# A change to a kernel

A Trainium2 kernel in raw Bass. Each change is traced through the code before it is run; then its result is given, and at the end why.

## The inputs

From the reference program:

~~~python
kernel_name = 'mk_conv_preact_d4_conv_nchw512_r2_b0df36'
~~~

The reference program's inputs, by name, type and shape:

~~~text
x: float32 [2, 256, 32, 32]
L0_conv_dw_w: float32 [256, 1, 3, 3]
L0_conv_dw_b: float32 [256]
L0_conv_ln_g: float32 [256]
L0_conv_ln_b: float32 [256]
L0_conv_off_w: float32 [256, 288]
L0_conv_off_b: float32 [288]
L0_conv_mask_w: float32 [256, 144]
L0_conv_mask_b: float32 [144]
L0_conv_in_w: float32 [256, 256]
L0_conv_in_b: float32 [256]
L0_conv_out_w: float32 [256, 256]
L0_conv_out_b: float32 [256]
L1_conv_w_pw1: float32 [512, 256]
L1_conv_w_pw2: float32 [256, 512]
L1_conv_star_scale: float32 [1]
L1_conv_star_bias: float32 [1]
L1_conv_rw_fc1_w: float32 [128, 256, 1, 1]
L1_conv_rw_fc1_b: float32 [128]
L1_conv_rw_conv_w: float32 [128, 128, 1, 1]
L1_conv_rw_conv_b: float32 [128]
L1_conv_rw_fc2_w: float32 [2048, 128, 1, 1]
L1_conv_rw_fc2_b: float32 [2048]
L1_conv_sp_fc1_w: float32 [128, 256, 3, 3]
L1_conv_sp_fc1_b: float32 [128]
L1_conv_sp_fc2_w: float32 [2048, 128, 3, 3]
L1_conv_sp_fc2_b: float32 [2048]
L1_conv_complex_weights: float32 [32, 17, 4, 2]
L1_conv_spatial_weights: float32 [32, 32, 4]
L2_conv_w_qkv: float32 [768, 256]
L2_conv_w_dw: float32 [768, 1, 5, 5]
L2_conv_w_pw: float32 [768, 8, 1, 1]
L2_conv_w_proj: float32 [256, 512]
L2_conv_bn_gamma: float32 [256]
L2_conv_bn_beta: float32 [256]
L2_conv_bn_mean: float32 [256]
L2_conv_bn_var: float32 [256]
L3_conv_dw_w: float32 [256, 1, 3, 3]
L3_conv_dw_b: float32 [256]
L3_conv_bn1_g: float32 [256]
L3_conv_bn1_b: float32 [256]
L3_conv_bn1_m: float32 [256]
L3_conv_bn1_v: float32 [256]
L3_conv_pw_w: float32 [256, 256, 1, 1]
L3_conv_pw_b: float32 [256]
L3_conv_bn2_g: float32 [256]
L3_conv_bn2_b: float32 [256]
L3_conv_bn2_m: float32 [256]
L3_conv_bn2_v: float32 [256]
~~~

## The kernel

This version passes the check below. Parts that the changes do not touch are left out, as marked.

~~~python
from contextlib import ExitStack
import numpy as np
import concourse.bass as bass
from concourse import mybir
F32 = mybir.dt.float32
I32 = mybir.dt.int32
BF16 = mybir.dt.bfloat16
ALU = mybir.AluOpType
ACT = mybir.ActivationFunctionType
AX = mybir.AxisListType
B, C, H, W = 2, 256, 32, 32
PIX = H * W
P = 128
HALVES = C // P
COLS = B * PIX
# ... lines 16 to 18 left out
CHUNKS = COLS // BANK
G, K2 = 16, 9
XX = W // 2
NOM = 3 * G * K2
GH = G // HALVES
CG = C // G
XG = XX * GH
NPT = K2 * XG
ND = 5
# ... lines 28 to 52 left out
DW_ACC = {(0, 0): 4, (1, 0): 0, (1, 1): 2}
# ... lines 54 to 56 left out
PSUM_WEIGHTS = 16
POOL_IN_FIRST_HALF = (19, 21, 24)
# ... lines 59 to 63 left out
    def add(self, ins):
        ins.then_inc(self.sem, 1)
        self.n += 1
        return self.n
# ... lines 68 to 72 left out
def channel_columns():
    names, at = {}, 0
    for name, width in (("dw0_w", 18), ("dw0_b", 2), ("ln_g", 2), ("ln_b", 2), ("out_b", 2),
# ... lines 76 to 78 left out
        names[name] = (at, at + width)
        at += width
    return names, at
def mixer_kernel(nc, x_in, out, w, xpad_dram, general_dram):
    cv_at, cv_n = channel_columns()
    with ExitStack() as ctx:
# ... lines 85 to 87 left out
        arena = ctx.enter_context(nc.sbuf_tensor("arena", [P, arena_words], F32))
        psum = ctx.enter_context(nc.psum_tensor("psum", [P, 8, BANK], F32))
        def words(at, n):
            assert at + n <= arena_words, (at, n)
            return arena[:, at:at + n]
# ... lines 93 to 96 left out
        X = take(HALVES * COLS).rearrange("p (h b q) -> p h b q", h=HALVES, b=B)
        Z = take(HALVES * B * HP * HP).rearrange("p (i y x) -> p i y x", y=HP, x=HP)
        z_base = HALVES * COLS
# ... lines 100 to 126 left out
        s_gn_sd, s_gn_coef, s_z = sem("gn_sd"), sem("gn_coef"), sem("z_padded_written")
        s_zc = sem("z_unpadded_written")
        s_zb = sem("z_border_zero")
        s_x_new = sem("x_updated")
        s_dve, s_pool = sem("dve_steps"), sem("pool_steps")
        s_out = sem("output_stored")
        o = L
        inw = words(o, 512).rearrange("p (k c) -> p k c", k=2); o += 512
        omw = words(o, 2 * NOM).rearrange("p (k c) -> p k c", k=2); o += 2 * NOM
        outw = words(o, 512).rearrange("p (k c) -> p k c", k=2); o += 512
        inb = words(o, C); o += C
        omb = words(o, NOM); o += NOM
        XSc = words(o, (XX + 4) * C).rearrange("p (x c) -> p x c", c=C); o += (XX + 4) * C
        XSd = words(o, 4 * (XX + 4) * P).rearrange("p (d x c) -> p d x c", d=4, c=P); o += 4 * (XX + 4) * P
        r1 = o; o += 2 * HALVES * COLS
        Zc = words(o, HALVES * COLS).rearrange("p (i q) -> p i q", q=PIX)
        OM = words(o, XX * NOM).rearrange("p (x o) -> p x o", o=NOM); o += XX * NOM
        mask = words(o, 2 * NPT).rearrange("p (h k g) -> p h k g", h=2, k=K2); o += 2 * NPT
# ... lines 145 to 151 stand in the diff
        dw_tmp = [words(wd_at + PIX * j, PIX) for j in range(3)]
        tap0 = words(wd_at + 3 * PIX, 9 * P).rearrange("p (a m) -> p a m", a=9)
        s_taps, s_dwt, s_dwb = sem("dw_tap_matrices"), sem("dw_by_tensor"), sem("dw_bias_added")
        s_dwp, s_dwa = sem("dw_tap_products"), sem("dw_tap_products_added")
        g1cm = words(r1, HALVES * COLS).rearrange("p (h x q) -> p h x q", h=HALVES, x=XX)
        hats = words(r1, 6 * NPT).rearrange("p (a k g) -> p a k g", a=6, k=K2)
        wk = [words(r1 + 6 * NPT, NPT), mask[:, 0].rearrange("p k g -> p (k g)")]
# ... lines 159 to 170 stand in the diff
        s_shz = sem("shift_border_zero")
        s_x1 = sem("x1_ready")
        s_lnv, s_lnsd = sem("ln_var"), sem("ln_sd")
        s_x1t, s_x1n = sem("x1_turned"), sem("x1_normalised")
        s_back, s_g1 = sem("x1n_turned_back"), sem("gelu_done")
        s_om, s_ome = sem("offset_mask_ready"), sem("offset_mask_evacuated")
        s_lgs, s_exp = sem("mask_logits_shifted"), sem("mask_exp")
        s_amax = sem("offset_amax")
        s_habs, s_mask, s_general = sem("hat_values"), sem("mask_ready"), sem("general_path_done")
        s_hat = [sem(f"hats_ready_{hf}") for hf in range(2)]
        s_wd = [sem(f"displacement_weights_{hf}") for hf in range(2)]
        s_pd, s_pp = sem("product_by_dve"), sem("product_by_pool")
        s_acc = sem("product_accumulated")
        s_outT, s_op, s_halo = sem("sampled_evacuated"), sem("out_projected"), sem("halo_columns")
        s_gen, s_gstep = sem("general_dma"), sem("general_step")
        o = L
        fc1w = words(o, 2 * P).rearrange("p (k c) -> p k c", k=2); o += 2 * P
        convw = words(o, P); o += P
# ... lines 189 to 204 left out
        sr_act = words(o, COLS); o += COLS
        Zc1 = words(o, HALVES * COLS).rearrange("p (i q) -> p i q", q=PIX)
# ... lines 207 to 237 left out
        ya = [words(z_base + 512 * j, 512) for j in range(2)]
        yb = [words(z_base + 1024 + 512 * j, 512) for j in range(2)]
        y_w = [words(z_base + 2048 + 512 * j, 512) for j in range(2)]
        spec = [at.rearrange("p (a c) -> p a c", a=2) for at in
                (words(z_base + 3072, 1024), words(z_base + 4096, 1024), sr_act[:, 0:1024], sr_act[:, 1024:2048],
# ... lines 243 to 245 left out
        Zc2 = words(z_base, HALVES * COLS).rearrange("p (i q) -> p i q", q=PIX)
        spare_tmp = words(z_base + HALVES * COLS, 1024)
        rden = words(z_base + HALVES * COLS, BANK)
        qkvw = words(o, 2 * 768).rearrange("p (k c) -> p k c", k=2)
        num_s = [words(at, BANK) for at in (o, o + BANK)]; o += 1536
        num_s1 = num_s + [words(z_base + BANK * j, BANK) for j in range(6)]
        pwm = words(o, QKV_TILES * HALF).rearrange("p (t m) -> p t m", t=QKV_TILES); o += QKV_TILES * HALF
        EARLY_MATRICES, LATE_MATRIX = [0, 2, 4, 1, 5], 3
        pwt_at = {LATE_MATRIX: z_base + 3 * PIX}
# ... lines 255 to 267 left out
        flat = [words(o + COLS * t, COLS) for t in range(QKV_TILES)]; o += QKV_TILES * COLS
        tile_pad = B * QROW * QROW
        local = [words(o, COLS), flat[0], words(o + COLS, COLS), flat[1], words(o + 2 * COLS, COLS),
                 words(padq_at, COLS)]; o += 3 * COLS
        att = [flat[2], flat[3], words(padq_at + 2 * tile_pad, COLS), words(padq_at + 3 * tile_pad, COLS)]
# ... lines 273 to 303 left out
        early_tmp = [local[2][:, 0:PIX], local[2][:, PIX:COLS], spare_tmp]
# ... lines 305 to 312 left out
        def filter_tap(eng, t, b, a):
            wt = col("dw2_w", t * K5 + a)
            if a == TENSOR_TAPS[t]:
                return eng.tensor_scalar(filter_acc, tap_view(t, a, b), wt, None, ALU.mult)
# ... lines 317 to 319 left out
            return eng.scalar_tensor_tensor(dst, tap_view(t, a, b), wt, filter_acc, ALU.mult, ALU.add)
# ... lines 321 to 323 left out
        h3 = words(o, HALVES * COLS).rearrange("p (i q) -> p i q", q=PIX); o += HALVES * COLS
        o3 = words(o, HALVES * COLS).rearrange("p (i q) -> p i q", q=PIX); o += HALVES * COLS
        pk = small[:, 424:440].rearrange("p (a i) -> p a i", a=4)
        tap3_tmp = [words(o + 1024 * j, 1024) for j in range(2)]; o += 2048
        s_w3, s_dw3, s_h3 = sem("l3_weights_loaded"), sem("l3_dw_by_dve"), sem("l3_hidden")
        L0_PRODUCTS = 9
        s_kept, s_pw3, s_o3 = sem("l3_pruned"), sem("l3_pointwise"), sem("l3_result")
        acc3 = psum[:, 6:8, :].rearrange("p t (y x) -> p (t y) x", x=W)
        def tap3_view(i, tap):
            dy, dx = divmod(tap, 3)
            return Z[:, i, PAD - 1 + dy:PAD - 1 + dy + H, PAD - 1 + dx:PAD - 1 + dx + W]
        def filter3(eng, i, tap):
            dst = h3[:, i, :].rearrange("p (y x) -> p y x", y=H)
            wt = col("dw3_w", i // 2 * 9 + tap)
            if tap == 0:
                return eng.tensor_scalar(acc3, tap3_view(i, tap), wt, None, ALU.mult)
            if i == 3:
                return eng.scalar_tensor_tensor(dst, tap3_view(i, tap), wt, dst, ALU.mult, ALU.add)
            return eng.scalar_tensor_tensor(dst if tap == 8 else acc3, tap3_view(i, tap), wt, acc3, ALU.mult, ALU.add)
        ORDER = [2, 1, 3, 0, 4]
# ... lines 344 to 365 stand in the diff
            src = XSc[:, i:i + XX, hf * P:(hf + 1) * P] if j == 2 else XSd[:, j - (j > 2), i:i + XX, :]
# ... lines 367 to 385 stand in the diff
            dy, dx = divmod(tap, 3)
            return Z[:, 2 * k + b, PAD - 1 + dy:PAD - 1 + dy + H, PAD - 1 + dx:PAD - 1 + dx + W]
        def dw_sum(k, b):
            at = DW_ACC[k, b]
            return psum[:, at:at + 2, :].rearrange("p t (y x) -> p (t y) x", x=W)
        gen_x, gen_y, gen_hy, gen_w = (words(wd_at + NPT * j, NPT).rearrange("p (k g) -> p k g", k=K2) for j in range(4))
        gen_src, gen_acc = prods[0], prods[1]
        gen_tmp = gen_src[:, 0:NPT].rearrange("p (k g) -> p k g", k=K2)
        gen_dy, gen_dx = small[:, 440:441], small[:, 441:442]
        def restart(pool):
            pool.dma_reset(range(s_gen.num, s_gen.num + 1))
            pool.sem_clear(s_gen)
        def hat(me, g, out_, at, centre):
            me.link(g.tensor_scalar(out_, at, centre, None, ALU.subtract))
            me.link(g.tensor_scalar(gen_tmp, out_, 0.0, None, ALU.max))
            me.link(g.tensor_scalar(out_, out_, 0.0, None, ALU.min))
            me.link(g.tensor_tensor(out_, out_, gen_tmp, ALU.subtract))
            me.link(g.tensor_scalar(out_, out_, 1.0, 0.0, ALU.add, ALU.max))
        def general_path(pool, g, any_beyond):
            with pool.If(any_beyond > 0):
# ... lines 406 to 408 left out
                blank = xpad_dram.rearrange("b y x c -> (b y x c)").rearrange("(n p q) -> n p q", p=P, q=XX * P)
                for n in range(blank.shape[0]):
                    g.dma_start(blank[n], gen_acc).then_inc(s_gen, 16)
                    pool.wait_ge(s_gen, 16 * (n + 1))
                for b in range(B):
                    for s_ in range(2):
                        rows = XSc[b * 64 + s_:(b + 1) * 64:2, PAD:PAD + XX, :]
                        g.dma_start(xpad_dram[b, REACH:REACH + H, REACH + XX * s_:REACH + XX * (s_ + 1), :], rows).then_inc(s_gen, 16)
                        pool.wait_ge(s_gen, 16 * (blank.shape[0] + 1 + 2 * b + s_))
                restart(pool)
                pool.sem_clear(s_gstep)
                offs = OM[:, :, 0:2 * G * K2].rearrange("p x (h g k a) -> p h a k x g", h=2, g=GH, k=K2)
                for hf in range(HALVES):
                    me = Steps(pool, s_gstep)
                    for k in range(K2):
                        for a_, dst in ((0, gen_x), (1, gen_y)):
                            shift = float((k // 3, k % 3)[a_] - 1)
                            me.add(g.tensor_scalar(dst[:, k].rearrange("p (x g) -> p x g", g=GH), offs[:, hf, a_, k], shift, None, ALU.add))
# ... lines 427 to 429 left out
                    with pool.Fori(0, 2 * REACH) as i:
# ... lines 431 to 436 left out
                        with pool.Fori(0, 2 * REACH) as j:
# ... lines 438 to 443 left out
                            for b in range(B):
                                for s_ in range(2):
                                    src = xpad_dram[b, bass.ds(i, H), bass.ds(j + XX * s_, XX), hf * P:(hf + 1) * P]
# ... lines 447 to 449 left out
                            weight = gen_w[:, 0].rearrange("p (x g) -> p x g", g=GH).unsqueeze(3).to_broadcast([P, XX, GH, CG])
                            term = gen_src.rearrange("p (x g c) -> p x g c", g=GH, c=CG)
                            me.link(g.tensor_tensor(term, term, weight, ALU.mult))
# ... lines 453 to 458 left out
        def add_general(pool, g, any_beyond, n):
            with pool.If(any_beyond > 0):
                g.dma_start(prods[n % NB], general_dram[plan[n][0]], accum_op=ALU.add).then_inc(s_gen, 16)
# ... lines 462 to 465 left out
        def _(sp):
# ... lines 467 to 472 left out
            sp.dma_start(head_mask, w["head_mask"]).then_inc(s_const, 16)
            sp.dma_start(small[:, 96:103], w["small_consts"]).then_inc(s_const, 16)
            sp.dma_start(inw, w["in_w"].rearrange("(k p) c -> p k c", p=P)).then_inc(s_w0, 16)
            sp.dma_start(inb, w["in_b"].partition_broadcast(P)).then_inc(s_w0, 16)
            sp.dma_start(omw[:, :, 0:2 * G * K2], w["off_w"].rearrange("(k p) c -> p k c", p=P)).then_inc(s_w0, 16)
            sp.dma_start(omw[:, :, 2 * G * K2:], w["mask_w"].rearrange("(k p) c -> p k c", p=P)).then_inc(s_w0, 16)
            sp.dma_start(omb[:, 0:2 * G * K2], w["off_b"].partition_broadcast(P)).then_inc(s_w0, 16)
            sp.dma_start(omb[:, 2 * G * K2:], w["mask_b"].partition_broadcast(P)).then_inc(s_w0, 16)
            sp.dma_start(outw, w["out_w"].rearrange("(k p) c -> p k c", p=P)).then_inc(s_w0, 16)
            sp.wait_ge(s_xpe, 8)
            sp.wait_ge(s_shz, 2)
            sp.dma_start(XSc[1::2, 0:PAD], XSc[0::2, XX:XX + PAD]).then_inc(s_halo, 16)
            sp.dma_start(XSc[0::2, PAD + XX:], XSc[1::2, PAD:2 * PAD]).then_inc(s_halo, 16)
            sp.wait_ge(s_halo, 32)
            for hf in range(HALVES):
                for a, j in enumerate(ORDER[1:]):
                    if hf:
                        sp.wait_ge(s_acc, ND * (a + 2))
# ... lines 491 to 497 stand in the diff
            sp.dma_start(convw, w["conv_w"]).then_inc(s_w1, 16)
            sp.dma_start(dft, w["dft"]).then_inc(s_w1, 16)
            sp.dma_start(craw, w["spectra"]).then_inc(s_craw, 16)
            sp.dma_start(ccoef, w["spectra_coef"]).then_inc(s_craw, 16)
            sp.dma_start(sp1w, w["sp1_w"].rearrange("(k p) t c -> p k t c", p=P)).then_inc(s_w1b, 16)
            sp.dma_start(spw, w["spatial_w"]).then_inc(s_w1b, 16)
            sp.dma_start(fc2b.rearrange("p f n -> p (f n)"), w["fc2_b"]).then_inc(s_w1b, 16)
            sp.dma_start(pw2w, w["pw2_w"].rearrange("(k p) c -> p k c", p=P)).then_inc(s_w1b, 16)
            for c in range(3):
                sp.dma_start(chunk_at[c], w["fc2_w"][c]).then_inc(s_str[c], 16)
            for b in range(B):
                for t in range(WT):
                    sp.wait_ge(s_f1e, WT * b + t + 1)
                    sp.dma_start(w["bounce"][0, b, :, t, :], U[b][:, t, :]).then_inc(s_uo[b], 16)
            for b in range(B):
                sp.wait_ge(s_uo[b], 16 * WT)
                if b == 0:
# ... lines 515 to 538 left out
            for n, i in enumerate((0, 2, 1, 3)):
# ... lines 540 to 544 left out
        def _(pe):
# ... lines 546 to 561 left out
            for n in range(8):
# ... lines 563 to 566 left out
                for u in range(2):
                    for k in range(HALVES):
                        lhs = Zc[:, 2 * k:2 * k + 2, :].rearrange("p b q -> p (b q)")[:, 2 * n + u::XX]
# ... lines 570 to 572 left out
            for t in range(8):
# ... lines 574 to 577 left out
                for u in range(2):
                    for k in range(HALVES):
                        m = pe.transpose(psum[:, t, u * C + k * P:u * C + (k + 1) * P],
                                         x1cm[:, k, 2 * t + u::XX], ident)
                m.then_inc(s_x1t, 1)
            for t in range(8):
                q, k = divmod(t, 2)
                pe.wait_ge(s_x1n, 4 * (q + 1))
                for u in range(4):
                    m = pe.transpose(psum[:, t, u * P:(u + 1) * P], x1n[:, 4 * q + u, k * P:(k + 1) * P], ident)
                m.then_inc(s_back, 1)
            for t in range(XX):
                pe.wait_ge(s_g1, max(2 * (t // 4 + 1), t % 8 + 1))
                if t >= 8:
                    pe.wait_ge(s_ome, t - 7)
                for k in range(HALVES):
                    m = pe.matmul(psum[:, t % 8, 0:NOM], g1cm[:, k, t, :], omw[:, k], start=(k == 0), stop=(k == 1))
                m.then_inc(s_om, 1)
            pe.wait_ge(s_ome, XX)
            opened = set()
            for n in range(9):
                ky, kx = divmod(n, 3)
# ... lines 600 to 606 stand in the diff
                m.then_inc(s_wka, 1)
            pe.wait_ge(s_wd[0], 1)
            for n, (hf, j, i) in enumerate(plan):
                first, last = n % (ND * ND) == 0, n % (ND * ND) == ND * ND - 1
                if by_pool[n]:
                    pe.wait_ge(s_pp, upto_pool[n])
                else:
                    pe.wait_ge(s_pd, upto_dve[n])
                for xx in range(XX):
                    m = pe.matmul(psum[:, 4 * hf + xx // 4, xx % 4 * P:(xx % 4 + 1) * P], prods[n % NB][:, xx * P:(xx + 1) * P],
                                  ident, start=(first and xx % 4 == 0), stop=last, is_transpose=True, skip_group_check=True)
                m.then_inc(s_acc, 1)
            pe.wait_ge(s_outT, 8)
            for t in range(8):
                mh, q = divmod(t, 4)
                for k in range(HALVES):
                    m = pe.matmul(psum[:, t, :], outw[:, k, mh * P:(mh + 1) * P],
                                  outT[:, k, 4 * q:4 * q + 4, :], start=(k == 0), stop=(k == 1))
# ... lines 625 to 629 left out
            for c in range(CHUNKS):
                for k in range(HALVES):
# ... lines 632 to 636 left out
            for i in range(TILES + 3):
                if i < TILES:
# ... lines 639 to 643 left out
                    for k in range(HALVES):
# ... lines 645 to 664 left out
            for c in range(CHUNKS):
                b, yh = divmod(c, 2)
                for k in range(HALVES):
# ... lines 668 to 732 left out
            for i in range(TILES + 1):
                if 2 <= i < TILES:
                    spatial_weight(i)
                if i >= 1:
# ... lines 737 to 751 left out
                    if n % 4 == 3:
                        pe.wait_ge(s_o1e, n + 1)
                        pe.wait_ge(s_i2e, TILES)
                        for mh in range(HALVES):
# ... lines 756 to 766 left out
            for i in range(QKV_TILES * CHUNKS):
# ... lines 768 to 771 left out
                for k in range(HALVES):
# ... lines 773 to 807 left out
            def numerator(src, queries, s_):
# ... lines 809 to 812 left out
                elif src == 0:
# ... lines 814 to 818 left out
            def spread(src, s_):
# ... lines 820 to 825 left out
                elif src:
# ... lines 827 to 829 left out
            def local_set(i):
                n = next(n for n in range(len(Y_UNITS)) if i < sets_before[n + 1])
                (t, b), tap = Y_UNITS[n], i - sets_before[n]
                if tap == 0:
                    pe.wait_ge(s_pwm, (EARLY_MATRICES + [LATE_MATRIX]).index(t) + 1)
                    if n >= 2:
                        pe.wait_ge(s_yqe, n - 1)
                    elif n == 1:
# ... lines 838 to 845 left out
            def local_rest(n):
# ... lines 847 to 849 left out
                else:
                    pe.wait_ge(s_dwd, 2 * DVE_TILES.index(t) + b + 1)
# ... lines 852 to 885 left out
            def project(c, ks):
                for mh in range(HALVES):
# ... lines 888 to 919 left out
            for b in range(B):
                pe.wait_ge(s_kept, 2 * (b + 1))
                for mh in range(HALVES):
                    for c in range(2):
                        for k in range(HALVES):
# ... lines 925 to 928 left out
        def _(dve):
# ... lines 930 to 983 left out
            def evacuate_xproj(n):
                dve.wait_ge(s_xp, n + 1)
                v.tensor_tensor(XSc[:, PAD + 2 * n:PAD + 2 * n + 2, :], psum[:, XPROJ_BANKS[n % 4], :].rearrange("p (x c) -> p x c", c=C),
                                inb.unsqueeze(1).to_broadcast([P, 2, C]), ALU.add).then_inc(s_xpe, 1)
            after_first = 0
            for k, b in DW_ORDER:
                for tap in range(PE_TAPS.get((k, b), 0), 9):
                    if (k, b) != DW_ORDER[0] and tap == PE_TAPS[k, b]:
                        dve.wait_ge(s_dwb, b + 1)
                    elif tap:
# ... lines 994 to 1014 left out
            for t in range(XX):
# ... lines 1016 to 1018 left out
            for t in range(XX):
# ... lines 1020 to 1026 left out
            for t in range(XX):
                v.tensor_scalar(x1n[:, t, :], tiles[:, t, :], ln_rs[:, t:t + 1], ln_nb[:, t:t + 1],
                                ALU.mult, ALU.add).then_inc(s_x1n, 1)
            logits = OM[:, :, 2 * G * K2:].rearrange("p x (h g k) -> p h x g k", h=2, k=K2)
            for part in range(2):
                xs = slice(8 * part, 8 * part + 8)
                for t in range(8 * part, 8 * part + 8):
                    dve.wait_ge(s_om, t + 1)
                    v.tensor_tensor(OM[:, t, :], psum[:, t % 8, 0:NOM], omb, ALU.add).then_inc(s_ome, 1)
                dve.wait_ge(s_ome, 8 * (part + 1))
                me.add(v.tensor_reduce(amax_part[:, part:part + 1], OM[:, xs, 0:2 * G * K2], AX.XY, ALU.max, apply_absolute_value=True))
                for hf in range(2):
                    n = me.add(v.tensor_reduce(sm_t[:, hf].rearrange("p (x g) -> p x g", g=GH)[:, xs], logits[:, hf, xs], AX.X, ALU.max))
# ... lines 1040 to 1042 left out
                for hf in range(2):
                    v.tensor_tensor(mask_x[:, hf, :, xs], logits[:, hf, xs].rearrange("p x g k -> p k x g"),
                                    sm_t[:, hf].rearrange("p (x g) -> p x g", g=GH)[:, xs].unsqueeze(1).to_broadcast([P, K2, 8, GH]),
                                    ALU.subtract).then_inc(s_lgs, 1)
            for hf in range(2):
# ... lines 1048 to 1050 left out
                v.tensor_tensor(mask[:, hf], mask[:, hf], sm_t[:, hf].unsqueeze(1).to_broadcast([P, K2, XG]), ALU.mult).then_inc(s_mask, 1)
# ... lines 1052 to 1054 left out
            for ky in range(3):
                n = me.add(v.scalar_tensor_tensor(hats[:, 3 + ky], hats[:, 3 + ky], within, mask[:, 0], ALU.mult, ALU.mult))
            me.upto(n)
            for n in range(9):
                ky, kx = divmod(n, 3)
                if n >= 2:
                    dve.wait_ge(s_wka, n - 1)
                v.tensor_tensor(wk[n % 2], hats[:, 3 + ky].rearrange("p k g -> p (k g)"),
                                hats[:, kx].rearrange("p k g -> p (k g)"), ALU.mult).then_inc(s_wk, 1)
            dve.wait_ge(s_wka, 9)
            for n in range(len(plan)):
                if not by_pool[n]:
                    await_product_inputs(dve, n)
                    product(v, n).then_inc(s_pd, 1)
            for t in range(8):
# ... lines 1070 to 1074 left out
                xv = X[:, mh].rearrange("p b (r x) -> p x (b r)", x=XX)[:, 4 * q:4 * q + 4, :]
# ... lines 1076 to 1097 left out
            for c in range(CHUNKS):
# ... lines 1099 to 1101 left out
                for dx, (lo, hi) in enumerate(span):
                    n = me.add(v.tensor_reduce(rsums[:, dx, b, rows], hidden[:, b, rows, lo:hi], AX.X, ALU.add))
            me.upto(n)
            for dy, (lo, hi) in enumerate(span):
                n = me.add(v.tensor_reduce(means[:, 1 + 3 * dy:4 + 3 * dy, 2:4], rsums[:, :, :, lo:hi], AX.X, ALU.add))
# ... lines 1107 to 1114 left out
            v.tensor_tensor(logits1, logits1, lg_max.unsqueeze(1).to_broadcast([P, NF, 16]), ALU.subtract).then_inc(s_rl, 1)
# ... lines 1116 to 1118 left out
            me.link(v.tensor_tensor(logits1, logits1, lg_rec.unsqueeze(1).to_broadcast([P, NF, 16]), ALU.mult))
# ... lines 1120 to 1123 left out
            for g_, j in enumerate(ROUTE_PART):
# ... lines 1125 to 1137 left out
            def update_x1(m):
                b, q = divmod(m, 2)
                for mh in range(HALVES):
# ... lines 1141 to 1155 left out
            def mask_products(src):
                for b in range(B):
                    dve.wait_ge(s_vk, src * TILES + WT * (b + 1) if src else TILES)
                    v.tensor_tensor(vkm[:, src, b], vk_sum(src, b).rearrange("p (g m) -> p g m", g=2),
                                    head_mask.unsqueeze(1).to_broadcast([P, 2, P]), ALU.mult).then_inc(s_vkm, 1)
# ... lines 1161 to 1175 left out
            for t in DVE_TILES:
                for b in range(B):
                    dve.wait_ge(s_qp, CHUNKS * Q_ORDER.index(t) + 2 * (b + 1))
                    for tap in range(TENSOR_TAPS[t], K5):
                        if tap > TENSOR_TAPS[t]:
                            me.upto(tap_n)
                        elif (t, b) != (DVE_TILES[0], 0):
                            dve.wait_ge(s_dwd, 2 * DVE_TILES.index(t) + b)
# ... lines 1184 to 1202 left out
            for j in range(5):
# ... lines 1204 to 1210 left out
                if j >= 1:
                    b, q = divmod(j - 1, 2)
                    for mh in range(HALVES):
# ... lines 1214 to 1221 left out
            def keep_flags(a_, i, data, thresh):
                me.link(v.tensor_reduce(pk[:, 2 * a_, i:i + 1], data, AX.X, ALU.max))
                me.link(v.tensor_scalar(pk[:, 2 * a_ + 1, i:i + 1], pk[:, 2 * a_, i:i + 1], thresh, None, ALU.is_ge))
                return pk[:, 2 * a_ + 1, i:i + 1]
            def keep_hidden(a_, i):
                dve.wait_ge(s_h3, a_ + 1)
                keep = keep_flags(0, i, h3[:, i, :], DW_THRESH)
                v.tensor_scalar(h3[:, i, :], h3[:, i, :], keep, None, ALU.mult).then_inc(s_kept, 1)
            for i in (0, 1):
                for tap in range(9):
                    if tap:
                        me.upto(tap_n)
                    elif i:
# ... lines 1235 to 1248 left out
            for a_, i in enumerate((0, 2, 1, 3)):
                dve.wait_ge(s_o3, a_ + 1)
# ... lines 1251 to 1254 left out
        def _(act):
# ... lines 1256 to 1279 left out
            for tap in range(max(PE_TAPS.values())):
                ins = a.activation(tap0[:, tap, :], ident, ACT.Copy, scale=col("dw0_w", 9 + tap))
# ... lines 1282 to 1285 left out
            def tap_product(tap):
# ... lines 1287 to 1291 left out
                else:
                    ins = a.activation(dst, tap_image(0, 1, tap), ACT.Copy, scale=col("dw0_w", tap))
                ins.then_inc(s_dwp, 1)
            def add_bias(n):
                act.wait_ge(s_dwt, n + 1)
                at = psum[:, 2 * n:2 * n + 2, :].rearrange("p t q -> p (t q)")
                a.activation(at, at, ACT.Identity, bias=col("dw0_b", 1)).then_inc(s_dwb, 1)
# ... lines 1299 to 1321 left out
            def exponentials(part):
                for hf in range(2):
                    act.wait_ge(s_lgs, 2 * part + hf + 1)
                    at = mask_x[:, hf, :, 8 * part:8 * part + 8]
                    a.activation(at, at, ACT.Exp).then_inc(s_exp, 1)
            offs = OM[:, :, 0:2 * G * K2].rearrange("p x (h g k a) -> p h a k x g", h=2, g=GH, k=K2)
            def hat_values(dst, at):
                at_dst = [dst[:, k].rearrange("p k (x g) -> p k x g", g=GH) for k in range(3)]
                a.activation(at_dst[1], at, ACT.Abs)
                a.activation(at_dst[0], at, ACT.Relu, scale=-1.0)
                a.activation(at_dst[2], at, ACT.Relu).then_inc(s_habs, 1)
            exponentials(0)
            act.wait_ge(s_om, XX)
            act.wait_ge(s_ome, XX)
            hat_values(hats[:, 0:3], offs[:, 0, 0])
            exponentials(1)
            hat_values(hats[:, 3:6], offs[:, 0, 1])
            for ax in range(2):
                act.wait_ge(s_habs, ax + 1)
                ins = a.activation(hats[:, 3 * ax + 1], hats[:, 3 * ax + 1], ACT.Identity, scale=-1.0, bias=hat_shift[:, 0:1])
            ins.then_inc(s_hat[0], 1)
            act.wait_ge(s_general, 1)
            offs1_x = wk1.rearrange("p (k x g) -> p k x g", k=K2, g=GH)
            a.activation(offs1_x, offs[:, 1, 0], ACT.Copy).then_inc(s_habs, 1)
            hat_values(hats1_y, offs[:, 1, 1])
            act.wait_ge(s_habs, 4)
            act.wait_ge(s_lgs, 4)
            act.wait_ge(s_amax, 1)
            hat_values(hats1_x, offs1_x)
            for ax, h_ in enumerate((hats1_y, hats1_x)):
                act.wait_ge(s_habs, ax + 4)
                ins = a.activation(h_[:, 1], h_[:, 1], ACT.Identity, scale=-1.0, bias=hat_shift[:, 0:1])
# ... lines 1354 to 1369 stand in the diff
                a.activation(sr_act[:, c * BANK:(c + 1) * BANK], psum[:, c, :], ACT.Relu, bias=col("fc1_b")).then_inc(s_fc1r, 1)
            for c in range(CHUNKS):
                act.wait_ge(s_cv, c + 1)
                a.activation(sr_act[:, c * BANK:(c + 1) * BANK], psum[:, 4 + c, :], ACT.Relu, bias=col("conv_b"),
                             accum_out=racc[:, c:c + 1]).then_inc(s_cvr, 1)
            for i in range(TILES + 4):
                if i < TILES:
                    act.wait_ge(s_pw1, i + 1)
                    a.activation(xp[:, i, :], psum[:, i % 4, :], ACT.Relu).then_inc(s_pw1r, 1)
                if i >= 4:
                    n = i - 4
                    b, t = divmod(n, WT)
                    act.wait_ge(s_f1, n + 1)
                    if n == 0:
                        act.wait_ge(s_cwe, 1)
                    a.activation(U[b][:, t, :], psum[:, 4 + n % 4, :], ACT.Copy).then_inc(s_f1e, 1)
            for c in range(CHUNKS):
                act.wait_ge(s_sp, c + 1)
# ... lines 1388 to 1390 left out
            def copy_spectrum(i):
# ... lines 1392 to 1395 left out
                elif i == 2:
                    act.wait_ge(s_u, 1)
                a.activation(spec[i % NS], psum[:, 2 * (i % 2):2 * (i % 2) + 2, :], ACT.Copy).then_inc(s_f2e, 1)
# ... lines 1399 to 1401 left out
            a.activation(lg_rows, psum[:, 4, :], ACT.Copy).then_inc(s_lgc, 1)
# ... lines 1403 to 1408 left out
            a.activation(route[:, 0:2, :], psum[0:PARTS * NF, 4:6, :], ACT.Copy).then_inc(s_rtc, 1)
            for i in range(TILES + 2):
                if i + NS < TILES:
                    copy_spectrum(i + NS)
                if i >= 2:
# ... lines 1414 to 1419 left out
                    a.activation(U[b][:, t, :], psum[:, 6 + n % 2, :], ACT.Copy).then_inc(s_i2e, 1)
            for n in range(TILES):
# ... lines 1422 to 1425 left out
                a.activation(OT[b][:, :, t, :], psum[:, 2 + n % 2, :].rearrange("p (k j) -> p k j", k=KM), ACT.Copy).then_inc(s_o1e, 1)
            group_norm(2, Zc2)
            made = [0]
            def tap_products(count):
                for n in range(made[0], min(count, len(pool_taps))):
                    t, tap, b = pool_taps[n]
                    act.wait_ge(s_qp, CHUNKS * (Q_ORDER.index(t) + 1))
                    if n >= 3:
                        act.wait_ge(s_ta, n - 2)
                    a.activation(tap_tmp(n).rearrange("p (y x) -> p y x", y=H), tap_view(t, tap, b), ACT.Copy,
# ... lines 1436 to 1438 left out
            for i in range(QKV_TILES * CHUNKS):
# ... lines 1440 to 1442 left out
                a.activation(padq[:, t, b, 2 + 16 * yh:18 + 16 * yh, 2:2 + W], psum[:, i % 4, :].rearrange("p (y x) -> p y x", y=16),
                             ACT.Copy).then_inc(s_qp, 1)
                dst = flat[t][:, c * BANK:(c + 1) * BANK]
                if t in (1, 3):
                    a.activation(dst, psum[:, i % 4, :], ACT.Copy).then_inc(s_qf, 1)
                elif t in (0, 2):
# ... lines 1449 to 1453 left out
            def copy_turned(src, made):
                for i in range(TILES):
# ... lines 1456 to 1459 left out
                    a.activation(turned[n % 2], psum[:, 4 + n % 2, :], ACT.Copy).then_inc(s_trc, 1)
                    if src == 0:
                        tap_products(made + i)
            def copy_numerators(src, which=range(8)):
                for s_ in which:
# ... lines 1465 to 1468 left out
                    a.activation((num_s1[s_] if src else num_s[s_ % 2]), psum[:, num_bank(n), :], ACT.Copy).then_inc(s_ns, 1)
            def copy_local(n):
                t, b = Y_UNITS[n]
                act.wait_ge(s_yq, n + 1)
                for c, half, to in QUARTERS:
                    bank = psum[y_rows(to), y_banks(n)[half], :]
                    rows, q = y_rows(half), 2 * b + c
                    dst = local[t][rows, q * BANK:(q + 1) * BANK]
                    if t in (1, 3):
                        ins = a.activation(dst, bank, ACT.Copy)
                    elif t in (0, 2):
                        ins = a.activation(dst, bank, ACT.Relu, accum_out=kacc[rows, 1, t // 2, q:q + 1])
                    else:
                        ins = a.activation(dst, bank, ACT.Relu)
                ins.then_inc(s_yqe, 1)
            copy_turned(0, 15)
            for s_ in range(8):
                copy_numerators(0, [s_])
                if s_ in UNITS_DUE:
                    copy_local(UNITS_DUE.index(s_))
# ... lines 1489 to 1503 left out
            for tap in range(9):
                ins = a.activation(tap3[:, tap, :], ident, ACT.Copy, scale=col("dw3_w", 9 + tap))
# ... lines 1506 to 1518 left out
            for tap in range(POOL_TAPS3):
                if tap >= 2:
                    act.wait_ge(s_dwa, L0_PRODUCTS + tap - 1)
                a.activation(tap3_tmp[tap % 2].rearrange("p (y x) -> p y x", y=H), tap3_view(3, tap),
                             ACT.Copy, scale=col("dw3_w", 9 + tap)).then_inc(s_dwp, 1)
# ... lines 1524 to 1527 left out
            for n, i in enumerate((0, 2, 1, 3)):
                h, b = divmod(i, 2)
                act.wait_ge(s_pw3, n + 1)
                bank = (2 + 4 * b + 2 * h) % 8
                a.activation(o3[:, i, :].rearrange("p (c q) -> p c q", c=2), psum[:, bank:bank + 2, :], ACT.Relu,
                             scale=bn_inv[:, 4 + h:5 + h], bias=bn_off[:, 4 + h:5 + h]).then_inc(s_o3, 1)
        @block.gpsimd
        def _(pool):
# ... lines 1536 to 1543 left out
            g.memset(XSc[:, 0:PAD], 0.0)
            g.memset(XSc[:, PAD + XX:], 0.0).then_inc(s_shz, 1)
            g.memset(XSd, 0.0).then_inc(s_shz, 1)
            for tap in range(9):
                pool.wait_ge(s_dwp, tap + 1)
                dst = x1cm[:, 0, PIX:2 * PIX]
                if tap == 0:
                    g.tensor_copy(dst, dw_tmp[0]).then_inc(s_dwa, 1)
                else:
                    pool.wait_ge(s_dwa, tap)
                    g.tensor_tensor(dst, dst, dw_tmp[tap % 3], ALU.add).then_inc(s_dwa, 1)
            pool.wait_ge(s_amax, 1)
            me.link(g.partition_all_reduce(amax_all, amax, P, bass.bass_isa.ReduceOp.max))
            me.add(g.tensor_scalar(within, amax_all, 1.0, None, ALU.is_le))
            me.link(g.tensor_scalar(beyond, amax_all, 1.0, None, ALU.is_gt))
            any_beyond = pool.value_load(beyond[0:1, 0:1], min_val=0, max_val=1)
            general_path(pool, g, any_beyond)
            g.memset(small[:, 442:443], 0.0).then_inc(s_general, 1)
# ... lines 1562 to 1575 stand in the diff
                    else:
                        me.link(ins)
            for n in range(len(plan)):
                if by_pool[n]:
                    await_product_inputs(pool, n)
                    if n in last_of_half:
                        me.link(product(g, n))
                        add_general(pool, g, any_beyond, n)
                        g.memset(small[:, 443:444], 0.0).then_inc(s_pp, 1)
                    else:
                        product(g, n).then_inc(s_pp, 1)
            pool.wait_ge(s_acc, len(plan))
            pool.wait_ge(s_mask, 2)
            zero_border().then_inc(s_zb, 1)
            pool.wait_ge(s_craw, 32)
            n = me.add(g.tensor_tensor(cwe[:, 0], craw[:, 0], craw[:, 1], ALU.add))
            me.add(g.tensor_tensor(craw[:, 2], craw[:, 2], ccoef[:, 0], ALU.mult))
            me.link(g.tensor_tensor(craw[:, 3], craw[:, 3], ccoef[:, 1], ALU.mult))
# ... lines 1594 to 1612 left out
            for half in range(2):
                rows = y_rows(half)
                me.link(g.tensor_tensor(pwm[rows], pwm[rows], head_mask[rows, HALF * half:HALF * half + HALF].unsqueeze(1).to_broadcast([HALF, QKV_TILES, HALF]), ALU.mult))
            def tap_matrices(t):
                taps = TENSOR_TAPS[t]
                return g.tensor_tensor(pwt[t], pwm[:, t, :].unsqueeze(1).to_broadcast([P, taps, HALF]),
                                       col("dw2_w", t * K5, taps).unsqueeze(2).to_broadcast([P, taps, HALF]), ALU.mult)
            def denominator_weights(src):
                me.link(g.tensor_tensor(ksum[:, src], kacc[:, src, :, 0:4:2], kacc[:, src, :, 1:4:2], ALU.add))
                for gr in range(2):
                    ins = g.tensor_tensor(denw[:, src, :, gr, 16 * gr:16 * gr + 16], head_cols[:, 0:16].unsqueeze(1).to_broadcast([P, B, 16]),
                                          ksum[:, src, gr, :].unsqueeze(2).to_broadcast([P, B, 16]), ALU.mult)
# ... lines 1625 to 1629 left out
            for n, (t, tap, b) in enumerate(pool_taps):
                if tap == TENSOR_TAPS[t] and t == 5:
                    pool.wait_ge(s_yq, 2)
                if n == WEIGH_AT:
                    pool.wait_ge(s_qf, CHUNKS * (Q_ORDER.index(2) + 1))
# ... lines 1635 to 1638 left out
                if n == WEIGH_LOCAL_AT:
                    pool.wait_ge(s_yqe, Y_UNITS.index((2, 1)) + 1)
# ... lines 1641 to 1657 left out
def host_arrays(**i):
    at, n = channel_columns()
    cv = np.zeros((P, n), np.float32)
    def put(name, a):
        a = np.asarray(a, np.float32).reshape(-1, P, *np.shape(a)[1:]).reshape(-1, P, int(np.prod(np.shape(a)[1:]) or 1))
        lo, hi = at[name]
        cv[:, lo:hi] = a.transpose(1, 0, 2).reshape(P, hi - lo)
# ... lines 1665 to 1693 left out
    first, second, sign = spectra_maps()
    cw = i["L1_conv_complex_weights"].transpose(2, 3, 0, 1)
    r["spectra"] = np.stack([cw[:, part, m[:, 0], m[:, 1]] for part in (0, 1) for m in (first, second)], 1)
# ... lines 1697 to 1720 left out
def dft_rows():
    rows = []
    for t in range(WT):
        if t == 0:
            for ky in (0, H // 2):
                rows += [(ky, kx, 0) for kx in range(17)] + [(ky, kx, 1) for kx in range(1, 16)]
        for ky in ([1] if t == 0 else [2 * t, 2 * t + 1]):
            rows += [(ky, kx, part) for part in (0, 1) for kx in range(W)]
    return rows
def dft_constants():
# ... lines 1731 to 1734 left out
    for t in range(WT):
        for j, (ky, part) in enumerate(comps[t]):
            for y in range(H):
                ang = 2 * np.pi * ky * y / H
# ... lines 1739 to 1743 left out
    for a, t in enumerate((0, 1)):
        for m in range(P):
            ky, kx, part = rows[t * P + m]
            for j, (cy, cpart) in enumerate(comps[t]):
                if cy != ky:
                    continue
                for x in range(W):
                    q = 8 * (4 * j + x // 8) + x % 8
                    e = np.exp(-2j * np.pi * kx * x / W) / np.sqrt(W) * (1j if cpart else 1)
# ... lines 1753 to 1757 left out
def spectra_maps():
    first, second, sign = [], [], np.zeros((2, 1024), np.float32)
    for n, (ky, kx, part) in enumerate(dft_rows()):
        if kx in (0, W // 2):
            first.append((ky, kx)); second.append((-ky % H, kx)); sign[:, n] = 0.5, -0.5
        elif kx < W // 2:
            first.append((ky, kx)); second.append((ky, kx)); sign[:, n] = 0.5, 0.5
        else:
            first.append((-ky % H, W - kx)); second.append(first[-1]); sign[:, n] = -0.5, -0.5
    return np.array(first), np.array(second), sign
def kernel(**inputs):
# ... lines 1769 to 1774 left out
    aps = {k[:-5]: nc.dram_tensor(k, a.shape, mybir.dt.from_np(a.dtype), kind="ExternalInput").ap() for k, a in arrays.items()}
    out = nc.dram_tensor("out_dram", (B, C, PIX), F32, kind="ExternalOutput").ap()
    pad_image = nc.dram_tensor("xproj_padded", (B, PADDED, PADDED, C), F32).ap()
    general = nc.dram_tensor("general_sample", (HALVES, P, XX * P), F32).ap()
# ... lines 1779 to 1782 left out
~~~

## The check

Each version is built for the chip and then run in the instruction-level simulator with its race detector on. The run must end, and the outputs must be finite and agree with the reference within bounds. A version can fail by a data race, a semaphore race, a deadlock, NaN or inf, wrong values, a read of memory that it has not written, or a refusal by the build. The simulator fills memory that was never written with NaN and refuses most reads of bytes that still belong to an earlier tile.

## Change 1, to the kernel above

~~~diff
--- before.py
+++ after.py
@@ -145,7 +145,7 @@
         mask_x = mask.rearrange("p h k (x g) -> p h k x g", g=GH)
         amax_part = small[:, 444:446]
         wd_at = o
-        Wd = words(o, ND * ND * XG).rearrange("p (i j g) -> p i j g", i=ND, j=ND); o += ND * ND * XG
+        o += ND * ND * XG
         hats1_y = words(o, 3 * NPT).rearrange("p (a k g) -> p a k g", a=3, k=K2); o += 3 * NPT
         x1cm = words(r1, HALVES * COLS).rearrange("p (h q) -> p h q", h=HALVES)
         x1n = words(r1 + HALVES * COLS, HALVES * COLS).rearrange("p (x c) -> p x c", c=C)
@@ -159,12 +159,13 @@
         s_wk, s_wka = sem("weight_terms"), sem("weight_terms_added")
         wk1 = words(L, NPT)
         hats1_x = OM.rearrange("p x o -> p (x o)")[:, XX * NOM - 3 * NPT:].rearrange("p (a k g) -> p a k g", a=3, k=K2)
-        prods = [words(at, COLS) for at in (z_base, z_base + COLS, r1 + HALVES * COLS, r1 + (HALVES + 1) * COLS)]
+        prods = [words(at, COLS) for at in (z_base, z_base + COLS, r1 + HALVES * COLS, r1 + (HALVES + 1) * COLS,
+                                            wd_at + 9 * XG)]
         NB = len(prods)
         sm_t = words(z_base + 4096, 2 * XG).rearrange("p (h g) -> p h g", h=2)
         sm_r = words(z_base + 4096 + 2 * XG, 2 * XG).rearrange("p (h g) -> p h g", h=2)
         first_rest = words(wd_at, 9 * XG).rearrange("p (d g) -> p d g", d=9)
-        Wds = [None, OM.rearrange("p x o -> p (x o)")[:, 0:ND * ND * XG].rearrange("p (i j g) -> p i j g", i=ND, j=ND)]
+        Wd1 = OM.rearrange("p x o -> p (x o)")[:, 0:ND * ND * XG].rearrange("p (i j g) -> p i j g", i=ND, j=ND)
         outT = words(r1, HALVES * COLS).rearrange("p (h x q) -> p h x q", h=HALVES, x=XX)
         s_xp, s_xpe = sem("xproj_ready"), sem("xproj_evacuated")
         s_shift = [sem(f"xproj_shifted_{j}") for j in range(4)]
@@ -344,22 +345,24 @@
         plan = []
         for hf in range(HALVES):
             for j in ORDER:
-                for i in (range(ND), (0, 3, 1, 4, 2))[hf]:
+                for i in (range(ND), (3, 0, 4, 1, 2) if j == ORDER[0] else (0, 3, 1, 4, 2))[hf]:
                     plan.append((hf, j, i))
         last = plan.index((1, ORDER[-1], 4))
         plan[last], plan[-1] = plan[-1], plan[last]
         last_of_half = [len(plan) // 2 - 1, len(plan) - 1]
-        slots = [{(i, j): n for n, (hf, j, i) in enumerate(plan[:len(plan) // 2])},
-                 {(i, j): i * ND + j for i in range(ND) for j in range(ND)}]
-        by_pool = [n in POOL_IN_FIRST_HALF or (hf == 1 and slots[1][i, j] >= PSUM_WEIGHTS) for n, (hf, j, i) in enumerate(plan)]
+        slots = {(i, j): n for n, (hf, j, i) in enumerate(plan[:len(plan) // 2])}
+        second = {(i, j): 3 * a + i for a, j in enumerate(ORDER) for i in range(3)}
+        second[3, ORDER[3]] = 15
+        by_pool = [n in POOL_IN_FIRST_HALF or (hf == 1 and (i, j) not in second) for n, (hf, j, i) in enumerate(plan)]
         def first_weight_at(slot):
             return divmod(slot + 16 if slot < PSUM_WEIGHTS else slot - PSUM_WEIGHTS, 4)
-        def weight_of(hf, j, i):
-            slot = slots[hf][i, j]
-            if slot < PSUM_WEIGHTS:
-                bank, at = (4, 0)[hf] + slot // 4, slot % 4
-                return psum[:, bank, at * XG:(at + 1) * XG]
-            return first_rest[:, slot - PSUM_WEIGHTS, :] if hf == 0 else Wds[1][:, i, j, :]
+        def weight_of(n):
+            hf, j, i = plan[n]
+            if by_pool[n]:
+                return Wd1[:, i, j, :] if hf else first_rest[:, n - PSUM_WEIGHTS, :]
+            slot = second[i, j] if hf else n % PSUM_WEIGHTS
+            bank, at = (4, 0)[hf] + slot // 4, slot % 4
+            return psum[:, bank, at * XG:(at + 1) * XG]
         upto_dve = np.cumsum([not b for b in by_pool]).tolist()
         upto_pool = np.cumsum(by_pool).tolist()
         def shifted(hf, j, i):
@@ -367,19 +370,21 @@
             return src.rearrange("p x (g c) -> p x g c", c=CG)
         def product(eng, n):
             hf, j, i = plan[n]
-            weight = weight_of(hf, j, i).rearrange("p (x g) -> p x g", g=GH).unsqueeze(3).to_broadcast([P, XX, GH, CG])
+            weight = weight_of(n).rearrange("p (x g) -> p x g", g=GH).unsqueeze(3).to_broadcast([P, XX, GH, CG])
             return eng.tensor_tensor(prods[n % NB].rearrange("p (x g c) -> p x g c", g=GH, c=CG),
                                      shifted(hf, j, i), weight, ALU.mult)
         def await_product_inputs(eng, n):
             hf, j, i = plan[n]
-            if slots[hf][i, j] >= PSUM_WEIGHTS:
+            if by_pool[n]:
                 eng.wait_ge(s_wd[hf], 1)
             elif hf:
-                eng.wait_ge(s_wd[1], 2)
+                eng.wait_ge(s_wd[1], 7 if (i, j) == (3, ORDER[3]) else ORDER.index(j) + 2)
+            elif n >= PSUM_WEIGHTS:
+                eng.wait_ge(s_wd[0], n // 4 - 2)
             if j == 2:
                 eng.wait_ge(s_halo, 32)
             else:
-                eng.wait_ge(s_shift[j - (j > 2)], 32 * (hf + 1))
+                eng.wait_ge(s_shift[j - (j > 2)], 64 * (hf + 1))
             if n >= NB:
                 eng.wait_ge(s_acc, n - NB + 1)
         def tap_image(k, b, tap):
@@ -491,7 +496,8 @@
                     d = 2 * (j - 2)
                     for b in range(B):
                         lo, hi = b * 64 + max(0, -d), b * 64 + 64 - max(0, d)
-                        sp.dma_start(XSd[lo:hi, j - (j > 2)], XSc[lo + d:hi + d, :, hf * P:(hf + 1) * P]).then_inc(s_shift[j - (j > 2)], 16)
+                        for lo, hi in ((lo, lo + 48), (lo + 48, hi)):
+                            sp.dma_start(XSd[lo:hi, j - (j > 2)], XSc[lo + d:hi + d, :, hf * P:(hf + 1) * P]).then_inc(s_shift[j - (j > 2)], 16)
             sp.wait_ge(s_x_new, 8)
             for dst, name in ((fc1w, "fc1_w"), (pw1w, "pw1_w")):
                 sp.dma_start(dst, w[name].rearrange("(k p) c -> p k c", p=P)).then_inc(s_w1, 16)
@@ -600,7 +606,7 @@
                 pe.wait_ge(s_wk, n + 1)
                 for i in range(3):
                     for j in range(3):
-                        bank, at = first_weight_at(slots[0][kx + i, ky + j])
+                        bank, at = first_weight_at(slots[kx + i, ky + j])
                         m = pe.matmul(psum[:, bank, at * XG:(at + 1) * XG], ident, wk[n % 2][:, (3 * i + j) * XG:(3 * i + j + 1) * XG],
                                       start=(bank not in opened), stop=(n == 8), skip_group_check=True)
                         opened.add(bank)
@@ -1354,16 +1360,28 @@
             ins.then_inc(s_hat[1], 1)
             act.wait_ge(s_wka, 9)
             a.activation(first_rest.rearrange("p d g -> p (d g)"), psum[:, 0:3, :].rearrange("p t q -> p (t q)")[:, 0:9 * XG], ACT.Copy).then_inc(s_wd[0], 1)
-            for hf in range(2):
-                act.wait_ge(s_acc, ND * ND * (hf + 1))
-                for q in range(4):
-                    a.activation(outT[:, hf, 4 * q:4 * q + 4, :], psum[:, 4 * hf + q, :].rearrange("p (x q) -> p x q", x=4),
-                                 ACT.Copy).then_inc(s_outT, 1)
-                if hf == 0:
-                    act.wait_ge(s_wd[1], 1)
-                    act.wait_ge(s_outT, 4)
-                    a.activation(psum[:, 0:4, :].rearrange("p t q -> p (t q)"),
-                                 Wds[1].rearrange("p i j g -> p (i j g)")[:, 0:COLS], ACT.Copy).then_inc(s_wd[1], 1)
+            for q in range(2):
+                act.wait_ge(s_pd, 4 * (q + 1))
+                a.activation(psum[:, 4 + q, :], first_rest[:, 4 * q:4 * q + 4, :].rearrange("p d g -> p (d g)"), ACT.Copy).then_inc(s_wd[0], 1)
+            def copy_sampled(hf, q):
+                a.activation(outT[:, hf, 4 * q:4 * q + 4, :], psum[:, 4 * hf + q, :].rearrange("p (x q) -> p x q", x=4),
+                             ACT.Copy).then_inc(s_outT, 1)
+            def second_weights(slot, weights):
+                a.activation(psum[:, 0:4, :].rearrange("p t (s g) -> p (t s) g", g=XG)[:, slot:slot + weights.shape[1], :],
+                             weights, ACT.Copy).then_inc(s_wd[1], 1)
+            act.wait_ge(s_acc, ND * ND)
+            act.wait_ge(s_wd[1], 1)
+            copied = 0
+            for a_, j in enumerate(ORDER):
+                while copied * 4 <= min(3 * a_ + 2, 15):
+                    copy_sampled(0, copied)
+                    copied += 1
+                act.wait_ge(s_outT, copied)
+                second_weights(3 * a_, Wd1[:, 0:3, j, :])
+            second_weights(15, Wd1[:, 3, ORDER[3]:ORDER[3] + 1, :])
+            act.wait_ge(s_acc, 2 * ND * ND)
+            for q in range(4):
+                copy_sampled(1, q)
             group_norm(1, Zc1)
             for c in range(CHUNKS):
                 act.wait_ge(s_fc1, c + 1)
@@ -1562,14 +1580,14 @@
             pool.wait_ge(s_mask, 2)
             me.link(g.tensor_scalar(mask[:, 1], mask[:, 1], within, None, ALU.mult))
             pool.wait_ge(s_hat[1], 1)
-            me.add(g.memset(Wds[1], 0.0))
+            me.add(g.memset(Wd1, 0.0))
             for ky in range(3):
                 me.link(g.tensor_tensor(hats1_y[:, ky], hats1_y[:, ky], mask[:, 1], ALU.mult))
             for ky in range(3):
                 for kx in range(3):
                     me.link(g.tensor_tensor(wk1, hats1_y[:, ky].rearrange("p k g -> p (k g)"),
                                             hats1_x[:, kx].rearrange("p k g -> p (k g)"), ALU.mult))
-                    window = Wds[1][:, kx:kx + 3, ky:ky + 3, :]
+                    window = Wd1[:, kx:kx + 3, ky:ky + 3, :]
                     ins = g.tensor_tensor(window, window, wk1.rearrange("p (i j g) -> p i j g", i=3, j=3), ALU.add)
                     if ky == 2 and kx == 2:
                         ins.then_inc(s_wd[1], 1)
~~~

### Trace

1. Hunks in order.
   - `Wd` is dropped, but `o` still advances by 25·128 = 3200 words.
   - `prods` gains a fifth buffer at `wd_at + 9*XG`, so `NB` = 5. `Wds[1]` becomes `Wd1`.
   - The plan, `slots`, `second`, `by_pool` and `weight_of(n)` change. They touch PSUM banks 4-7 for the first half and 0-3 for the second.
   - `await_product_inputs` gets new `s_wd` and `s_shift` counts.
   - Each `XSd` DMA is split in two.
   - The PE weight loop uses the new `slots` name.
   - ACT gains two copies `first_rest` → banks 4 and 5, and six copies `Wd1` → banks 0-3 interleaved with `copy_sampled`.
   - Pool only has a rename.

2. Fifth buffer. XG = 128, so `first_rest` is wd_at+0..1152 and `prods[4]` is +1152..3200, ending where `hats1_y` begins. Earlier tenants are `dw_tmp` (+0..3072), `tap0` (+3072..4224) and `gen_*`. The first two belong to the depthwise stage, which feeds x1 and therefore everything before product 4. Is `gen_y` live at that time? It is used only in `general_path`; whatever keeps DVE out of `prods[0]` and `prods[1]` then stands near lines left out (1052 to 1054). `prods[4]` comes later than `prods[0]` on the same engine, so it adds no earlier access. `add_general` uses n = 24 and 49, both 4 mod 5, both the buffer Pool just wrote. Space does not grow.

3. Ring depth. Product n waits `s_acc` ≥ n-4, and the previous user of the slot is n-5, whose accumulation gives `s_acc` = n-4. For n=5 that is 1, for n=25 it is 21, and for n=49 it is 45. This agrees.

4. Shift DMAs. With j=1, d=-2, b=0: lo=2, hi=64, giving pieces 2..50 and 50..64. With d=4, b=1: 64..124, giving 64..112 and 112..124. The inner tuple is built before `lo, hi` are rebound. Each half has 2·2·16 = 64 increments, matching `64 * (hf + 1)`. The second half's DMAs wait `s_acc` ≥ 10 for j=1, after products 5..9, which themselves waited for 64. Closed.

5. First-half slots. PE puts slots 0..15 in banks 4..7 and 16..24 in banks 0..2; ACT copies the latter to `first_rest`, then `s_wd[0]`=1. New: bank 4 gets `first_rest[:,0:4]` (n=16..19) after `s_pd` ≥ 4, and bank 5 gets `[4:8]` (n=20..23) after `s_pd` ≥ 8. DVE n=16 reads slot 0 of bank 4 after `s_wd[0]` ≥ 2, and n=22 reads bank 5 position 2 after ≥ 3. Pool's 19, 21 and 24 read `first_rest` 3, 5 and 8. The values agree. Banks: when ACT writes bank 4, DVE is at n ≥ 4 (bank 5 or later); when it writes bank 5, DVE is at n ≥ 8 (bank 6). PE is in banks 0-3. No collision here.

6. Who orders ACT's read of `first_rest` after ACT's own write? The write ends `.then_inc(s_wd[0], 1)`; the next instruction waits only `s_pd` ≥ 4. Those are DVE products 0..3. None has n ≥ NB, all have j = 2 and n < 16, so their waits are `s_halo` and earlier ones, `s_wka` among them. None waits on `s_wd[0]`. PE waits for `s_wd[0]` ≥ 1, but these products wait for nothing that PE does after that. So the q=0 read has no completion edge from the write. For q=1, product 7 waits `s_acc` ≥ 3, hence PE, hence `s_wd[0]` ≥ 1, which is ordered. The Trainium skill's VectorE page says that queue order does not make a same-engine read-after-write safe, and it names a ScalarE case too. The kernel guards such pairs elsewhere, as `act.wait_ge(s_habs, ax + 1)` shows. The real time gap is large (four products against one copy), but no semaphore states it. This stays open as an unordered pair.

7. Transition to hf=1. plan[25] = (1,2,3) belongs to Pool. PE writes bank 4 for it only after consuming n=16..24, so DVE's reads of banks 4 and 5 are over. Closed.

8. Second-half mapping. `second` gives slot 3a+i for i<3, plus (3,0) → 15. Pool keeps nine products, including n=49 = (1,4,4) after the swap. ACT copies `Wd1[:,0:3,j,:]` to slots 3a..3a+2: shape [P,3,128]. The last copy is [P,1,128]. `s_wd[1]` goes 1 (Pool), then 2..6, then 7; DVE waits index+2, or 7 for (3,0). The counts agree. `copied` becomes 1, 2, 3, 3, 4 before slots 0-2, 3-5, 6-8, 9-11 and 12-14, so each bank is evacuated, and waited for on `s_outT`, before it is overwritten.

9. Can DVE and ACT be in one of these banks together? After the first copy, `s_wd[1]` = 2 releases DVE n=26, (1,2,0), slot 0, bank 0. Its other waits, `s_halo` and `s_acc` ≥ 22, are already met because ACT passed `s_acc` ≥ 25. DVE then reads bank 0 for n=26, 28 and 29, each 2048 elements with one PSUM input, about 2 µs. Meanwhile ACT runs `copy_sampled(0, 1)`, waits `s_outT` ≥ 2, and issues `second_weights(3, ...)`. Slots 3..5 are bank 0 words 384..511 and bank 1 words 0..255. Nothing makes ACT wait on `s_pd`, and DVE needs only `s_wd[1]` ≥ 2 for j=2. So ACT writes bank 0 while DVE reads bank 0 in the same partitions. The Trainium skill's PSUM page says any two engines on one bank and quadrant at once raise a collision, disjoint columns included, and asks for guarding by bank. The words differ, so it is not an overlap of bytes, but it is a bank conflict. Slots 6..8 (banks 1 and 2), 9..11 (bank 2) and 15 (bank 3) give the same shape if DVE has advanced that far. The removed code released DVE only after all of banks 0-3 were written.

10. Deadlock and final phase. ACT's `s_pd` waits of 4 and 8 need early products and PE, and no later ACT step. PE needs `s_wd[0]` = 1, already given. ACT's `s_acc` ≥ 25 needs Pool's 24, which needs no later ACT step. `s_outT` still totals 8. No cycle is found.

11. Weighing. Values, counts and space hold. Two orderings are missing: the ACT read of `first_rest` with no completion edge, met first and unordered on every schedule, and the ACT write into bank 0 beside DVE's reads of it, which overlap in time by the estimate in step 9. Both belong to the data-race class. What could still let the version pass is a detector that takes ACT's queue order as completion order and compares bytes rather than banks. The forecast is a data race.

Verdict before the run: it fails with a data race (chance of passing: 30 in 100).

### Result

The version failed with a data race.

~~~text
RaceCondition: Single-core race (core 0)
READ(arena) without proper synchronization with prior op WRITE(arena) which is Activation instruction #56, but this READ is only synchronized with Activation instructions through #53.
Prior Instruction I-4427 : ACT Activation wait:S[weight_terms_added]>=9 out=[dt.float32@arena_set+45747:[[53000, 128], [1, 1152]]] in=[dt.float32@psum_set:[[4096, 128], [1, 1152]], 0, 1, 0] func=ActivationFunctionType.Copy  update:S[displacement_weights_0]++1
Current Instruction I-4429 : ACT Activation wait:S[product_by_dve]>=4 out=[dt.float32@psum_set+2048:[[4096, 128], [1, 512]]] in=[dt.float32@arena_set+45747:[[53000, 128], [1, 512]], 0, 1, 0] func=ActivationFunctionType.Copy  update:S[displacement_weights_0]++1
~~~

## Trying a fix

Step 6: I-4427 (#56) writes 1152 words at arena+45747, I-4429 reads 512 of them, and `product_by_dve` >= 4 orders ACT only through #53. ACT needs its own count of `s_wd[0]`. Step 9's bank sharing is mended by releasing DVE one copy later, after the neighbouring write.

~~~diff
--- before.py
+++ after.py
@@ -379,5 +379,5 @@
                 eng.wait_ge(s_wd[hf], 1)
             elif hf:
-                eng.wait_ge(s_wd[1], 7 if (i, j) == (3, ORDER[3]) else ORDER.index(j) + 2)
+                eng.wait_ge(s_wd[1], 7 if (i, j) == (3, ORDER[3]) else ORDER.index(j) + 3)
             elif n >= PSUM_WEIGHTS:
                 eng.wait_ge(s_wd[0], n // 4 - 2)
@@ -1361,4 +1361,5 @@
             act.wait_ge(s_wka, 9)
             a.activation(first_rest.rearrange("p d g -> p (d g)"), psum[:, 0:3, :].rearrange("p t q -> p (t q)")[:, 0:9 * XG], ACT.Copy).then_inc(s_wd[0], 1)
+            act.wait_ge(s_wd[0], 1)
             for q in range(2):
                 act.wait_ge(s_pd, 4 * (q + 1))
~~~

The wait on `s_wd[0]` >= 1 gives both reads of `first_rest` a completion edge. In the second half the five groups now wait for 3 to 7, and `s_wd[1]` reaches 7 without any DVE step of that half, so no cycle arises. No count or space changes. The remaining risk is a race in left-out lines over the fifth buffer's words, which the first stop may have hidden. Chance of passing: 84 in 100.

The patched version passed the check.

The pass confirms that no race remains that the check reports, not that the bank edit was needed: no run tested it alone, and nothing was run on a chip. The patch cures the race; ACT and DVE keep the interleaving. Each group of DVE products loses its overlap with the next `Wd1` copy. For `ORDER[3]`, slots 9..11 in bank 2, that is more order than needed: a count of 5 would do.

## Why change 1 failed

A semaphore count orders a read after a write only if it is met after that write's own completion, on the same engine too. The message applies this rule, and the VectorE page supports it. Before the change no ACT instruction read `first_rest`: DVE and Pool did, behind `eng.wait_ge(s_wd[hf], 1)`.

On a chip the skill's VectorE page reports stale same-engine reads without a semaphore, a ScalarE accumulator used as `scale` among them, when the instructions follow directly, and one intervening DVE op removes the DVE case. Here ACT probably idles over four DVE products first, so harm is possible but not established (not run).

The trace in hindsight. Steps 5 and 6 decided it and hold: the exact pair, the exact wait, and why q = 1 is ordered through `s_acc` while q = 0 is not. The result settles the doubt that step 6 left open. Step 2 leans on left-out lines for what keeps DVE out of `prods` during `general_path`. Step 9's bank conflict was not judged by any run: the failing run stopped at the first fault, and the patched version had both edits. In the patched version DVE is released for a group only after the last ACT copy that touches the group's banks: counts 3, 4 and 5 for the first three groups, 7 for the last and for slot 15.

To carry over. When an engine newly reads a buffer that it wrote itself earlier, check that some wait between the two is met only after that write's completion, or that an explicit drain stands between them; a count from another engine serves only if that engine waited for the write, itself or through a third engine, before the step that raises the count.
